# A change to a kernel

A Trainium2 kernel in raw Bass. Each change is traced through the code before it is run; then its result is given, and at the end why.

## The inputs

From the reference program:

~~~python
kernel_name = 'mk_sandwich_d2_jaxref_r8_255d4e'
~~~

The reference program's inputs, by name, type and shape:

~~~text
L0_attn_hidden_states: float32 [2, 1024, 256]
L0_attn_slope_rate: float32 [16, 1, 1]
L0_attn_w_qkv: float32 [6144, 256]
L0_attn_w_gate: float32 [2048, 256]
L0_attn_w_out: float32 [256, 2048]
L0_attn_norm_w: float32 [2048]
L0_ffn_gate_w: float32 [16, 256]
L0_ffn_w_gate_up: float32 [16, 256, 352]
L0_ffn_w_down: float32 [16, 176, 256]
L0_ffn_shared_gate_up: float32 [256, 704]
L0_ffn_shared_down: float32 [352, 256]
L1_attn_Wq: float32 [256, 256]
L1_attn_bq: float32 [256]
L1_attn_Wk: float32 [256, 32]
L1_attn_bk: float32 [32]
L1_attn_Wv: float32 [256, 32]
L1_attn_bv: float32 [32]
L1_attn_Wo: float32 [256, 256]
L1_attn_bo: float32 [256]
L1_ffn_w_gate_up: float32 [2048, 256]
L1_ffn_w_down: float32 [256, 1024]
~~~

## The kernel

This version passes the check below. Parts that the changes do not touch are left out, as marked.

~~~python
import numpy as np
import concourse.bass as bass
from concourse import mybir
from concourse.alu_op_type import AluOpType as ALU
from contextlib import ExitStack
F32 = mybir.dt.float32
F32R = mybir.dt.float32r
BF16 = mybir.dt.bfloat16
I32 = mybir.dt.int32
ACT = mybir.ActivationFunctionType
AX = mybir.AxisListType
P = 128
BATCH, SEQ, HID = 2, 1024, 256
# ... lines 14 to 16 left out
SEG = 512
SEGS = TOK // SEG
TPS = SEG // P
NH, HD = 16, 128
BLK = 32
RMS_EPS, LN_EPS = 1e-6, 1e-5
PAIRS = NH // 2
DMA = 16
def three_passes(nc, out, lhs, rhs, first=True, last=True, skip=False):
    (lh, ll), (rh, rl) = lhs, rhs
    nc.tensor.matmul(out, lh, rh, start=first, stop=False, skip_group_check=skip)
    nc.tensor.matmul(out, lh, rl, start=False, stop=False, skip_group_check=skip)
    return nc.tensor.matmul(out, ll, rh, start=False, stop=last, skip_group_check=skip)
# ... lines 30 to 48 left out
    def banks(self, n, first=0):
# ... lines 50 to 53 left out
class Chain:
    def __init__(self, eng, sem, base=0):
        self.eng, self.sem, self.base, self.n = eng, sem, base, 0
    def step(self, ins):
        self.n += 1
        ins.then_inc(self.sem, 1)
    def link(self, ins):
        self.step(ins)
        self.wait()
    def wait(self):
        self.eng.wait_ge(self.sem, self.base + self.n)
# ... lines 65 to 67 left out
        self.slopes, self.neg, self.cols = c.sb("slopes", [P, NH]), c.sb("neg", [P, NH]), c.sb("cols", [P, 1])
# ... lines 69 to 104 left out
class Norms:
    ROUNDS = SEGS + 2
    def __init__(self, c, keep, tag, y, banks, z_all=None, pool_from=SEGS + 1):
        self.pool_from, self.added, self.z_y_ready = pool_from, c.sem(f"{tag}_added"), c.sem(f"{tag}_z_y")
        self.keep, self.y, self.banks, self.z_all = keep, y, banks, z_all
        sb = lambda n, shape, dt=F32: c.sb(f"{tag}_{n}", shape, dt)
        self.stats, self.mean_var = sb("stats", [P, 2 * TPS, 6]), sb("mean_var", [P, 2 * TPS, 2])
        self.spread, self.root, self.scale, self.shift = (sb(n, [P, 2 * TPS]) for n in ("spread", "root", "scale", "shift"))
        self.z_y = sb("z_y", [P, TPS, HID]) if y is not None else None
        self.z_one = sb("z_x", [P, TPS, HID]) if z_all is None else None
        self.spread_ready, self.root_ready, self.affine_ready, self.z_x_ready, self.turned, self.high, self.low = (
            c.sem(f"{tag}_{n}") for n in ("spread", "root", "affine", "z_x", "turned", "high", "low"))
        self.first = 0 if y is not None else 1
# ... lines 118 to 123 left out
    def dve_round(self, dve, chain, r, y_wait=None, split=True):
        n = r - self.first
        if r <= SEGS:
            if self.y is not None and 1 <= r < self.pool_from:
                xs = self.tiles(self.keep.x, r - 1)
# ... lines 129 to 140 left out
            chain.wait()
            for col, _ in columns:
                chain.step(dve.bn_aggr(self.mean_var[:, col, :], self.stats[:, col, :]))
            chain.wait()
            at = self.span(r)
            dve.tensor_scalar(self.spread[:, at], self.mean_var[:, at, 1], LN_EPS, None, ALU.add).then_inc(self.spread_ready, 1)
        if r >= 2 and split:
            self.dve_low(dve, r - 2)
        if r <= SEGS:
            dve.wait_ge(self.root_ready, n + 1)
            chain.link(dve.reciprocal(self.scale[:, at], self.root[:, at]))
            dve.scalar_tensor_tensor(self.shift[:, at], self.mean_var[:, at, 0], -1.0, self.scale[:, at], ALU.mult, ALU.mult).then_inc(self.affine_ready, 1)
            if self.y is not None and r < SEGS:
# ... lines 154 to 160 left out
                chain.wait()
    def dve_low(self, dve, g):
        for k in range(KT):
            dve.wait_ge(self.high, KT * g + k + 1)
            at = slice(g * SEG, (g + 1) * SEG)
            dve.tensor_tensor(self.keep.xT_lo[:, k, at], self.banks[k][:], self.keep.xT_hi[:, k, at].bitcast(F32),
                              ALU.subtract).then_inc(self.low, 1)
    def pool_add(self, pool, r):
        pool.wait_ge(self.z_y_ready, (r - self.pool_from + 1) * TPS)
        xs = self.tiles(self.keep.x, r - 1)
        pool.tensor_tensor(xs, xs, self.z_y[:], ALU.add).then_inc(self.added, 1)
    def act_root(self, act, r, split=True):
        if r <= SEGS:
            act.wait_ge(self.spread_ready, r - self.first + 1)
            at = self.span(r)
            act.activation(self.root[:, at], self.spread[:, at], ACT.Sqrt).then_inc(self.root_ready, 1)
        if r >= 2 and split:
            self.act_high(act, r - 2)
    def act_high(self, act, g):
        for k in range(KT):
            act.wait_ge(self.turned, KT * g + k + 1)
            act.activation(self.keep.xT_hi[:, k, g * SEG:(g + 1) * SEG], self.banks[k][:], ACT.Copy).then_inc(self.high, 1)
    def act_apply(self, act, r):
        if not 1 <= r <= SEGS:
            return
        act.wait_ge(self.affine_ready, r - self.first + 1)
        for j in range(TPS):
            last = act.activation(self.z_x(r - 1)[:, j, :], self.keep.x[:, (r - 1) * TPS + j, :], ACT.Identity,
                                  scale=self.scale[:, TPS + j:TPS + j + 1], bias=self.shift[:, TPS + j:TPS + j + 1])
# ... lines 190 to 198 left out
class AttentionOutput:
# ... lines 200 to 203 left out
        self.ones_ready, self.sums, self.spread_ready, self.root_ready, self.factor_ready, self.back, self.y_ready = (
            c.sem(n) for n in ("ones", "sums", "spread", "root", "factor", "back", "y_ready"))
    def columns(self, g):
        return slice(g * TPS, (g + 1) * TPS)
    def pe_sums(self, pe, g, banks):
        pe.wait_ge(self.ones_ready, 1)
        for j in range(TPS):
            toks = slice((g * TPS + j) * P, (g * TPS + j + 1) * P)
            last = pe.matmul(banks[0][:, 2 * j:2 * j + 2], self.keep.squares[:, toks], self.ones[:], start=True, stop=True)
        last.then_inc(self.sums, 1)
    def dve_factor(self, dve, g, banks):
        at = self.columns(g)
        dve.wait_ge(self.sums, g + 1)
        dve.tensor_scalar(self.spread[:, at], banks[0][:, 0:2 * TPS].rearrange("p (t a) -> p t a", a=2)[:, :, 0],
                          1.0 / (NH * HD), RMS_EPS, ALU.mult, ALU.add).then_inc(self.spread_ready, 1)
        dve.wait_ge(self.root_ready, g + 1)
        dve.reciprocal(self.factor[:, at], self.root[:, at]).then_inc(self.factor_ready, 1)
    def act_root(self, act, g):
        at = self.columns(g)
        act.wait_ge(self.spread_ready, g + 1)
        act.activation(self.root[:, at], self.spread[:, at], ACT.Sqrt).then_inc(self.root_ready, 1)
    def pe_turn(self, pe, g, banks):
        pe.wait_ge(self.spread_ready, g + 1)
        for half in range(2):
            for i in range(2):
                for f in range(KT):
                    at = slice((2 * half + i) * P, (2 * half + i + 1) * P)
                    last = pe.transpose(banks[half][:, i * HID + f * P:i * HID + (f + 1) * P], self.keep.acc[:, g, f, at], self.keep.ident[:])
            last.then_inc(self.back, 1)
    def act_take(self, act, g, banks):
        act.wait_ge(self.factor_ready, g + 1)
        for half in range(2):
            act.wait_ge(self.back, 2 * g + half + 1)
# ... lines 237 to 240 left out
def linear_attention(nc, keep, x, slope, w_pairs, wout_pairs, norm_w, output, after):
    with Scope(nc, "lin") as c:
        raw = c.sb("raw", [P, KT, 1024])
        w_hi, w_lo = c.sb("w_hi", [P, KT, 1024], F32R), c.sb("w_lo", [P, KT, 1024], F32R)
# ... lines 245 to 254 left out
        bank = c.banks(8)
        sem = c.sem
        raw_in, raw_out_in, norm_sem = sem("raw_in"), sem("raw_out_in"), sem("norm_in")
        w_hi_done, w_lo_done, wo_done, wo_hi_done = sem("w_hi"), sem("w_lo"), sem("wo"), sem("wo_hi")
# ... lines 259 to 272 left out
        COL = {("q", 0): 0, ("k", 0): 1, ("q", 1): 2, ("k", 1): 3, ("g", 0): 4, ("g", 1): 5}
        def pe_pass(pe, hp, first, last_pass=False):
            def project(job, a, to, seg):
                cols = slice(COL[job, a] * P, (COL[job, a] + 1) * P)
                toks = slice(seg * SEG, (seg + 1) * SEG)
# ... lines 278 to 283 left out
            for seg in range(SEGS):
# ... lines 285 to 302 left out
                for b in range(2):
                    if not (first and seg <= 1):
                        pe.wait_ge(acc_sb, 2 * t - 3 + b)
                    for j in range(2):
                        toks = slice(seg * SEG + (2 * b + j) * P, seg * SEG + (2 * b + j + 1) * P)
# ... lines 308 to 323 left out
                for a in range(2):
                    pe.wait_ge(q_sb, 2 * t + 2)
                    pe.wait_ge(k_sb, 2 * t + 2)
                    for j in range(TPS):
                        cols = slice(j * P, (j + 1) * P)
# ... lines 329 to 348 left out
                for a in range(2):
# ... lines 350 to 352 left out
                    for j in range(TPS):
                        cols = slice(j * P, (j + 1) * P)
# ... lines 355 to 372 left out
        def act_split(act, hp):
            act.wait_ge(raw_in, DMA * (hp + 1))
            for f in range(KT):
                act.activation(w_hi[:, f, :], raw[:, f, :], ACT.Copy).then_inc(w_hi_done, 1)
        def act_pass(act, hp, first, last):
            for seg in range(SEGS):
                t = 4 * hp + seg
                start = first and seg == 0
                for a in range(2):
# ... lines 382 to 384 left out
                    act.activation(q[:, a, :], bank[2 * a][:], ACT.Silu).then_inc(q_sb, 1)
                    act.wait_ge(k_mm, 2 * t + 1 + a)
                    act.activation(k[:, a, :], bank[2 * a + 1][:], ACT.Silu).then_inc(k_sb, 1)
                for b in range(2):
                    act.wait_ge(v_mm, 2 * t + 1 + b)
                    act.activation(v[:, 2 * b:2 * b + 2, :, :].rearrange("p c a e -> p (c a e)"), bank[4 + b][:], ACT.Silu).then_inc(v_sb, 1)
                for a in range(2):
# ... lines 392 to 394 left out
                    act.activation(th[:, a, :], bank[6 + a][:], ACT.Tanh, scale=0.5).then_inc(th_sb, 1)
# ... lines 396 to 399 left out
                for a in range(2):
                    act.wait_ge(t_mm, 2 * t + 1 + a)
                    act.activation(kd[:, a, :], bank[a][:], ACT.Copy, scale=k_dec[:, a:a + 1]).then_inc(kd_sb, 1)
# ... lines 403 to 406 left out
                for a in range(2):
                    act.wait_ge(o_mm, 2 * t + 1 + a)
                    act.activation(o[:, a, :], bank[a][:], ACT.Copy).then_inc(o_sb, 1)
# ... lines 410 to 422 left out
        def gate(dve, chain, t):
            for a in range(2):
# ... lines 425 to 429 left out
                dve.tensor_tensor(g_lo[:, a, :], g[:, a, :], g_hi[:, a, :].bitcast(F32), ALU.subtract).then_inc(g_sb, 1)
        def dve_split(dve, hp):
            for f in range(KT):
                dve.wait_ge(w_hi_done, 2 * hp + 1 + f)
                dve.tensor_tensor(w_lo[:, f, :], raw[:, f, :], w_hi[:, f, :].bitcast(F32), ALU.subtract).then_inc(w_lo_done, 1)
        def accumulate(dve, t, seg):
            for f in range(KT):
                dve.wait_ge(w_mm, 2 * t + 1 + f)
                part = keep.acc[:, seg, f, :]
                dve.tensor_tensor(part, part, bank[4 + f][:], ALU.add).then_inc(acc_sb, 1)
        def dve_pass(dve, hp, first, last, chain, norms_chain=None):
            for seg in range(SEGS):
# ... lines 442 to 445 left out
                if seg == 0:
                    two = bass.ds(2 * hp, 2)
                    dve.wait_ge(decays.masked, 2 if first else NH)
# ... lines 449 to 452 left out
                    dve.tensor_scalar(half_norm[:], norm_in[:, two], 0.5, None, ALU.mult).then_inc(heads_sb, 1)
                    dve.wait_ge(heads_sb, hp + 1)
                for a in range(2):
                    dve.wait_ge(q_sb, 2 * t + 1 + a)
                    dve.tensor_tensor(C4(qd[:, a, :]), C4(q[:, a, :]), q_dec[:, a:a + 1, :].broadcast_to([P, TPS, P]),
                                      ALU.mult).then_inc(qd_sb, 1)
                for a in range(2):
                    dve.wait_ge(s_mm, 2 * t + 1 + a)
                    dve.tensor_tensor(C4(st[:, a, :]), C4(bank[2 + a][:]), mask[:, a:a + 1, :].broadcast_to([P, TPS, P]),
                                      ALU.mult).then_inc(st_sb, 1)
# ... lines 463 to 466 left out
                if seg == 0:
# ... lines 468 to 470 left out
                    dve.tensor_tensor(wo_lo[:], raw_out[:], wo_hi[:].bitcast(F32), ALU.subtract).then_inc(wo_done, 1)
                for a in range(2):
                    dve.wait_ge(d_mm, 2 * t + 1 + a)
                    for j in range(n_states(seg)):
# ... lines 475 to 478 left out
                        else:
                            dve.wait_ge(state_sb, states(t, seg, a, j) if j else states(t - 1, seg - 1, a, n_states(seg - 1)))
                            dve.scalar_tensor_tensor(new, state[:, a, j, :], c_dec[:, a:a + 1], grown, ALU.mult, ALU.add).then_inc(state_sb, 1)
                if last and seg:
# ... lines 483 to 485 left out
                    after.dve_round(dve, norms_chain, seg - 1, lambda half: dve.wait_ge(output.y_ready, 2 * seg - 1 + half), split=False)
                if first and seg + 1 < SEGS:
                    norms.dve_low(dve, seg + 1)
                if first and seg + 3 <= SEGS:
# ... lines 490 to 493 left out
        def pool_pass(pool, hp, first):
            for seg in range(SEGS):
                part = keep.squares[:, seg * SEG:(seg + 1) * SEG]
                for a in range(2):
# ... lines 498 to 501 left out
                    pool.tensor_tensor(part, part, sq[:, a, :], ALU.add).then_inc(squares_sb, 1)
                if first and seg == 2:
                    decays.pool_heads(pool, 2, NH)
        STEPS_FIRST, STEPS = 1 + 4 + 6 * (SEGS - 1), 4 + 6 * SEGS
        with nc.Block() as block:
            @block.sync
            def _(sp):
                decays.load(sp, slope)
                tiles = x.rearrange("b (t p) f -> p (b t) f", p=P)
                for g in range(SEGS):
                    at = slice(g * TPS, (g + 1) * TPS)
                    sp.dma_start(keep.x[:, at, :], tiles[:, at, :]).then_inc(x_in[g], DMA)
# ... lines 514 to 553 left out
            def _(act):
                norms.act_root(act, 1)
# ... lines 556 to 558 left out
                norms.act_root(act, 2, split=False)
# ... lines 560 to 574 left out
def allocate(nc, keep, c):
    keep.x = c.sb("x", [P, TT, HID])
# ... lines 577 to 579 left out
def lay_out_linear(w_qkv, w_gate, w_out, norm_w):
# ... lines 581 to 585 left out
    wo = w_out.reshape(HID, PAIRS, 2, HD).transpose(1, 3, 2, 0)
    return {"wp": np.ascontiguousarray(w), "wop": np.ascontiguousarray(wo), "nw": np.ascontiguousarray(norm_w.reshape(NH, HD).T)}
class Affine:
    def __init__(self, c, tag, used):
        sb = lambda n, shape, dt=F32: c.sb(f"{tag}_{n}", shape, dt)
        self.stats, self.mean_var = sb("stats", [P, TPS, 6]), sb("mean_var", [P, TPS, 2])
        self.var, self.scale, self.shift, self.t = (sb(n, [P, TPS]) for n in ("var", "scale", "shift", "t"))
        self.stats_ready, self.ready, self.spread_ready, self.root_ready = (c.sem(f"{tag}_{n}") for n in ("stats", "affine", "spread", "root"))
        self.used, self.power, self.powered = used, sb("power", [P, TPS]), c.sem(f"{tag}_powered")
    def statistics(self, dve, chain, tiles, g, half):
        js = (2 * half, 2 * half + 1)
        for j in js:
            chain.step(dve.bn_stats(self.stats[:, j, :], tiles[:, j, :]))
        chain.wait()
        for j in js:
            if g and j == 0:
                dve.wait_ge(self.ready, g)
            dve.bn_aggr(self.mean_var[:, j, :], self.stats[:, j, :]).then_inc(self.stats_ready, 1)
    def dve_quick_scale(self, dve, chain, g):
        dve.wait_ge(self.stats_ready, TPS * (g + 1))
        dve.tensor_scalar(self.var[:], self.mean_var[:, :, 1], LN_EPS, None, ALU.add).then_inc(self.spread_ready, 1)
        dve.wait_ge(self.root_ready, 1)
        chain.link(dve.reciprocal(self.scale[:], self.t[:]))
        dve.scalar_tensor_tensor(self.shift[:], self.mean_var[:, :, 0], -1.0, self.scale[:], ALU.mult, ALU.mult).then_inc(self.ready, 1)
    def act_root(self, act):
        act.wait_ge(self.spread_ready, 1)
        act.activation(self.t[:], self.var[:], ACT.Sqrt).then_inc(self.root_ready, 1)
    def scale_and_shift(self, eng, chain, g):
        eng.wait_ge(self.stats_ready, TPS * (g + 1))
        chain.step(eng.tensor_scalar(self.t[:], self.mean_var[:, :, 0], -1.0, None, ALU.mult))
        chain.link(eng.tensor_scalar(self.var[:], self.mean_var[:, :, 1], LN_EPS, None, ALU.add))
        if g:
            eng.wait_ge(self.used, g)
        eng.wait_ge(self.powered, 1)
        chain.link(eng.tensor_tensor(self.scale[:], self.var[:], self.power[:], ALU.pow))
        eng.tensor_tensor(self.shift[:], self.t[:], self.scale[:], ALU.mult).then_inc(self.ready, 1)
class AddNorm:
    def __init__(self, c, keep, tag, y, z=None, added=None):
        self.x, self.y = keep.x, y
        self.z = c.sb(f"{tag}_z", [P, TPS, HID])[:] if z is None else z
        self.z_ready, self.added = c.sem(f"{tag}_z"), added or c.sem(f"{tag}_added")
        self.affine = Affine(c, tag, self.z_ready)
    def statistics(self, dve, chain, g, half):
        self.affine.statistics(dve, chain, self.y[:, g * TPS:(g + 1) * TPS, :], g, half)
    def dve_apply(self, dve, chain, g):
        if g:
            dve.wait_ge(self.added, g)
        for j in range(TPS):
            last = dve.tensor_scalar(self.z[:, j, :], self.y[:, g * TPS + j, :], self.affine.mean_var[:, j, 0:1], self.affine.scale[:, j:j + 1],
                                     ALU.subtract, ALU.mult)
            chain.step(last) if j + 1 < TPS else last.then_inc(self.z_ready, 1)
        chain.wait()
    def act_apply(self, act, g):
        act.wait_ge(self.affine.ready, g + 1)
# ... lines 640 to 645 stand in the diff
        eng.tensor_tensor(xs, xs, self.z, ALU.add).then_inc(self.added, 1)
def apply(act, z, tiles, affine):
    for j in range(TPS):
        last = act.activation(z[:, j, :], tiles[:, j, :], ACT.Identity, scale=affine.scale[:, j:j + 1], bias=affine.shift[:, j:j + 1])
    return last
class TurnNorm:
    def __init__(self, c, keep, tag, z):
        self.keep, self.banks, self.z = keep, None, z
        self.z_ready, self.turned, self.high, self.low = (c.sem(f"{tag}_{n}") for n in ("z", "turned", "high", "low"))
        self.affine = Affine(c, tag, self.z_ready)
    def statistics(self, dve, chain, g, half):
        self.affine.statistics(dve, chain, self.keep.x[:, g * TPS:(g + 1) * TPS, :], g, half)
    def act_apply(self, act, g):
        act.wait_ge(self.affine.ready, g + 1)
        if g:
            act.wait_ge(self.turned, KT * g)
        apply(act, self.z, self.keep.x[:, g * TPS:(g + 1) * TPS, :], self.affine).then_inc(self.z_ready, 1)
    def pe_turn(self, pe, g):
        pe.wait_ge(self.z_ready, g + 1)
        for k in range(KT):
            if g:
                pe.wait_ge(self.low, KT * (g - 1) + k + 1)
            for j in range(TPS):
                last = pe.transpose(self.banks[k][:, j * P:(j + 1) * P], self.z[:, j, k * P:(k + 1) * P], self.keep.ident[:])
            last.then_inc(self.turned, 1)
    def act_high(self, act, g):
        for k in range(KT):
            act.wait_ge(self.turned, KT * g + k + 1)
            act.activation(self.keep.xT_hi[:, k, g * SEG:(g + 1) * SEG], self.banks[k][:], ACT.Copy).then_inc(self.high, 1)
    def dve_low(self, dve, g):
        for k in range(KT):
            dve.wait_ge(self.high, KT * g + k + 1)
            at = slice(g * SEG, (g + 1) * SEG)
            dve.tensor_tensor(self.keep.xT_lo[:, k, at], self.banks[k][:], self.keep.xT_hi[:, k, at].bitcast(F32),
                              ALU.subtract).then_inc(self.low, 1)
class Fetched:
    def __init__(self, c, widths, up, down):
        self.widths = widths
        self.raw = up.rearrange("p (k n) -> p k n", k=KT)
        self.raw_d = down.rearrange("p (j f) -> p j f", f=HID)
# ... lines 686 to 688 left out
            sp.dma_start(self.raw[:, f, :], w_up[f * P:(f + 1) * P, :]).then_inc(self.up_in, DMA)
        for j, w in enumerate(self.widths):
            start = sum(self.widths[:j])
            sp.dma_start(self.raw_d[0:w, j, :], w_down[start:start + w, :]).then_inc(self.down_in, DMA)
LOADED_PAD = 16
class SwigluWeights:
    def __init__(self, c, widths, fetched=None):
        J, W = len(widths), sum(widths)
        n_up = KT * 2 * W
        if fetched is None:
            self.loaded = c.sb("loaded", [P, n_up + J * HID + LOADED_PAD])
            fetched = Fetched(c, widths, self.loaded[:, 0:n_up], self.loaded[:, n_up:n_up + J * HID])
        self.raw, self.raw_d, self.up_in, self.down_in, self.load = fetched.raw, fetched.raw_d, fetched.up_in, fetched.down_in, fetched.load
        self.w_lo, self.w_hi = c.sb("w_lo", [P, KT, 2 * W], F32R), c.sb("w_hi", [P, KT, 2 * W], F32R)
        self.d_lo, self.d_hi = c.sb("d_lo", [P, J, HID], F32R), c.sb("d_hi", [P, J, HID], F32R)
        self.up_hi, self.down_hi, self.up_lo, self.down_lo = (c.sem(n) for n in ("up_hi", "down_hi", "up_lo", "down_lo"))
class Swiglu:
    def __init__(self, nc, c, keep, y, banks, widths, start=0, weights=None, place=None):
        self.start = start
        place = place or c
        self.nc, self.keep, self.y, self.bank, self.widths = nc, keep, y, banks, widths
        self.J, self.W = len(widths), sum(widths)
        self.starts = [sum(widths[:j]) for j in range(self.J)]
# ... lines 712 to 717 stand in the diff
        self.h_hi, self.h_lo = place.sb("h_hi", [P, 2, SEG], F32R), place.sb("h_lo", [P, 2, SEG], F32R)
        self.g_mm, self.u_mm, self.down_mm, self.silu_sb, self.h_sb, self.y_sb = (
            c.sem(n) for n in ("g_mm", "u_mm", "down_mm", "silu", "h", "y"))
    def columns(self, j):
        return [slice(b + self.starts[j], b + self.starts[j] + self.widths[j]) for b in (0, self.W)]
    def act_high(self, act, j):
        w = self.widths[j]
        act.wait_ge(self.up_in, KT * DMA)
        for cols in self.columns(j):
            act.activation(self.w_hi[:, :, cols], self.raw[:, :, cols], ACT.Copy).then_inc(self.up_hi, 1)
        act.wait_ge(self.down_in, self.J * DMA)
        act.activation(self.d_hi[0:w, j, :], self.raw_d[0:w, j, :], ACT.Copy).then_inc(self.down_hi, 1)
    def dve_low(self, dve, j):
        w = self.widths[j]
        for i, cols in enumerate(self.columns(j)):
            dve.wait_ge(self.up_hi, 2 * j + i + 1)
# ... lines 734 to 758 stand in the diff
        dve.tensor_tensor(h_lo, h, h_hi.bitcast(F32), ALU.subtract).then_inc(self.h_sb, 1)
# ... lines 760 to 773 stand in the diff
        n, w = (g - self.start) * self.J + j, self.widths[j]
        b = n % 2
        pe.wait_ge(self.h_sb, n + 1)
# ... lines 777 to 785 stand in the diff
        last.then_inc(self.down_mm, 1)
FFN = [P] * 8
def feed_forward(nc, keep, y, before, turn, fetched, out):
    with Scope(nc, "ffn") as c:
# ... lines 790 to 806 stand in the diff
                pool.memset(after.affine.power[:], -0.5).then_inc(after.affine.powered, 1)
                before.affine.scale_and_shift(pool, chain, 1)
                before.add(pool, 1)
                for g in range(SEGS):
                    if g + 1 < SEGS:
                        turn.affine.scale_and_shift(pool, chain, g + 1)
                    if g:
                        after.affine.scale_and_shift(pool, chain, g - 1)
                        after.add(pool, g - 1)
# ... lines 816 to 821 stand in the diff
                net.dve_low(dve, 0)
                turn.dve_low(dve, 0)
                net.dve_low(dve, 1)
                for g in range(SEGS):
                    for j in range(J):
                        if g == 0 and j + 2 < J:
                            net.dve_low(dve, j + 2)
                        net.dve_step(dve, chain, g, j)
                        if j < 2 and g + 1 < SEGS:
                            dve.wait_ge(before.added, g + 2)
                            turn.statistics(dve, chain, g + 1, j)
                        if 2 <= j < 4 and g:
                            dve.wait_ge(net.y_sb, 2 * g)
                            after.statistics(dve, chain, g - 1, j - 2)
                        if j == 4 and g + 1 < SEGS:
# ... lines 837 to 848 stand in the diff
                turn.act_high(act, 0)
                net.act_high(act, 1)
                before.act_apply(act, 1)
                for g in range(SEGS):
                    for j in range(J):
                        if g == 0 and j + 2 < J:
                            net.act_high(act, j + 2)
                        net.act_step(act, g, j)
                        if g + 1 < SEGS:
                            if j == 2:
# ... lines 859 to 872 stand in the diff
                for g in range(SEGS):
                    pe.wait_ge(turn.low, KT * (g + 1))
                    for j in range(J):
                        net.pe_up(pe, g, j)
                        if j >= 2 or g:
                            n = g * J + j - 2
# ... lines 879 to 886 stand in the diff
SLOT_TILES += SLOT_TILES % 2
SLOTS = SLOT_TILES * P
class Router:
    def __init__(self, nc, c, keep, banks, place):
        self.nc, self.keep = nc, keep
        used = [0]
        def placed(*shape):
            n = int(np.prod(shape))
            part = place[:, used[0]:used[0] + n]
            used[0] += n
            return part if len(shape) == 1 else part.rearrange("p (a b) -> p a b", b=shape[1])
        self.logits_bank, self.turned_bank, self.ranks_bank, self.tokens_bank = banks
        self.gate = c.sb("gate", [P, KT, P])
        self.g_hi, self.g_lo = c.sb("g_hi", [P, KT, P], F32R), c.sb("g_lo", [P, KT, P], F32R)
        self.logits_T = c.sb("logits_T", [NE, TPS, P])
        full = lambda n, dt=F32: c.sb(n, [P, TT, NE], dt)
        self.score = keep.squares[:, 0:TT * NE].rearrange("p (t e) -> p t e", e=NE)
        self.key, self.rest, self.one1, self.one2 = (placed(TT, NE) for _ in range(4))
        self.top, self.total, self.best, self.where = (c.sb(n, [P, TT]) for n in ("top", "total", "best", "where"))
        self.chosen = full("chosen", BF16)
        self.before, self.every = c.sb("before", [P, P], BF16), c.sb("every", [P, P], BF16)
        self.rank_first, self.thresholds = c.sb("rank_first", [P, NE]), c.sb("thresholds", [P, NE])
        self.upto, self.counts_over = c.sb("upto", [P, NE, NE]), c.sb("counts_over", [P, NE, NE])
# ... lines 910 to 932 left out
    def pool_constants(self, pool):
        made, upto, before = self.made, self.upto, self.before
        iota = lambda out, pattern, base, mult: pool.iota(out, pattern=pattern, base=base, channel_multiplier=mult,
# ... lines 936 to 956 left out
    def dve_token_one_hot(self, dve, chain, b):
# ... lines 958 to 960 left out
        chain.step(dve.tensor_tensor(self.token_hot[b][:, :, 0, :], self.tile_hot[:], tiles(self.token_tile_no[:]), ALU.mult))
        chain.wait()
        dve.tensor_scalar(self.token_hot[b][:, :, 1, :], self.tile_hot[:], self.part_no[:, 0:1], None, ALU.mult).then_inc(self.token_hot_ready, 1)
# ... lines 964 to 971 left out
    def dve_tokens(self, dve, chain):
        dve.wait_ge(self.tokens_mm, 1)
        chain.link(dve.tensor_scalar(self.token_f[:], self.tokens_bank[:, 0:SLOT_TILES], float(P), None, ALU.mult))
        chain.link(dve.tensor_tensor(self.token_f[:], self.token_f[:], self.tokens_bank[:, SLOT_TILES:2 * SLOT_TILES], ALU.add))
        chain.link(dve.tensor_copy(self.keep.slot_token[:], self.token_f[:]))
    def act_gate(self, act):
        act.wait_ge(self.gate_in, DMA)
        act.activation(self.g_hi[:], self.gate[:], ACT.Copy).then_inc(self.gate_hi, 1)
    def dve_gate(self, dve):
        dve.wait_ge(self.gate_hi, 1)
        dve.tensor_tensor(self.g_lo[:], self.gate[:], self.g_hi[:].bitcast(F32), ALU.subtract).then_inc(self.gate_lo, 1)
    def pe_logits(self, pe, g):
        toks = slice(g * SEG, (g + 1) * SEG)
# ... lines 985 to 988 left out
        for f in range(KT):
            last = three_passes(self.nc, self.logits_bank[:], (self.g_hi[:, f, :], self.g_lo[:, f, :]),
                                (self.keep.xT_hi[:, f, toks], self.keep.xT_lo[:, f, toks]), f == 0, f == KT - 1)
        last.then_inc(self.logits_mm, 1)
    def act_logits(self, act, g):
# ... lines 994 to 996 left out
        act.activation(self.logits_T[:].rearrange("e t p -> e (t p)"), self.logits_bank[0:NE, :], ACT.Copy).then_inc(self.logits_sb, 1)
# ... lines 998 to 1004 left out
    def act_score(self, act, g):
        act.wait_ge(self.logits_T_mm, g + 1)
        act.activation(self.score[:, g * TPS:(g + 1) * TPS, :].rearrange("p t e -> p (t e)"), self.turned_bank[:, 0:TPS * NE],
                       ACT.Copy).then_inc(self.score_in, 1)
    def dve_shift(self, dve, chain):
# ... lines 1010 to 1012 left out
        dve.tensor_tensor(score[:], score[:], self.over_e(top[:]), ALU.subtract).then_inc(self.shifted, 1)
# ... lines 1014 to 1016 left out
    def dve_scores(self, dve, chain):
        score, top, total = self.score, self.top, self.total
        dve.wait_ge(self.exps, 1)
        chain.link(dve.tensor_reduce(total[:], score[:], AX.X, ALU.add))
        chain.link(dve.reciprocal(top[:], total[:]))
        chain.link(dve.tensor_tensor(score[:], score[:], self.over_e(top[:]), ALU.mult))
    def dve_choose(self, dve, chain, n):
# ... lines 1024 to 1028 left out
        chain.link(dve.tensor_tensor(key[:], key[:], self.over_t(self.rank_first[:]), ALU.mult))
        chain.link(dve.tensor_reduce(best[:], key[:], AX.X, ALU.max))
        chain.link(dve.tensor_tensor(one[:], key[:], self.over_e(best[:]), ALU.is_equal))
        if n == 0:
            chain.link(dve.scalar_tensor_tensor(self.rest[:], one[:], -2.0, self.score[:], ALU.mult, ALU.add))
        else:
            dve.tensor_tensor(self.chosen[:], self.one1[:], self.one2[:], ALU.add).then_inc(self.chosen_ready, 1)
    def pe_ranks(self, pe):
        chosen, every, bank = self.chosen, self.every, self.ranks_bank
# ... lines 1038 to 1047 left out
    def dve_slots(self, dve, chain):
# ... lines 1049 to 1055 left out
        chain.link(dve.tensor_reduce(tiles[:], counts_over[:], AX.X, ALU.add))
# ... lines 1057 to 1079 left out
def close_attention_and_route(nc, keep, y, output, norms, w_up, w_down, gate_w, tokens_x, expert_up):
    with Scope(nc, "route") as c:
        bank = c.banks(8)
# ... lines 1083 to 1085 left out
        net = Swiglu(nc, c, keep, y, bank, SHARED, weights=keep.shared)
        router = Router(nc, c, keep, (bank[4], bank[5], bank[6], bank[7]), net.weights.loaded)
        stored, own = c.sem("stored"), c.sem("own")
        L = SEGS - 1
        J = net.J
        STEPS = [(g, j) for g in range(SHARED_EARLY) for j in range(J)]
        with nc.Block() as block:
            @block.sync
            def _(sp):
# ... lines 1095 to 1099 left out
                for g in range(SEGS):
                    sp.wait_ge(norms.z_x_ready, g + 1)
                    at = slice(g * TPS, (g + 1) * TPS)
                    sp.dma_start(tiles[:, at, :], normed[:, at, :]).then_inc(stored, DMA)
                sp.wait_ge(stored, SEGS * DMA)
# ... lines 1105 to 1108 left out
            def _(dve):
# ... lines 1110 to 1114 left out
                norms.dve_round(dve, chain, L, lambda half: dve.wait_ge(output.y_ready, 2 * L + half + 1), split=False)
# ... lines 1116 to 1189 left out
def experts(nc, keep, w_down, tokens_x, sorted_y):
    with Scope(nc, "experts") as c:
# ... lines 1192 to 1198 left out
        X = 4
        xs, xT, silu, h, hT, ys = tiles(X, HID), tiles(2, KT * P), tiles(2, INNER), tiles(2, INNER), tiles(2, 2 * P), tiles(X, HID)
        xT = [a.rearrange("p (k t) -> p k t", k=KT) for a in xT]
        hT = [a[0:IH, :].rearrange("p (i t) -> p i t", i=2) for a in hT]
        bank = c.banks(8)
        down_in = c.sem("down_in")
        xs_in, stored = keep.xs_in, [c.sem(f"stored{b}") for b in range(X)]
        x_turned, xT_sb, gu_mm, silu_sb, h_sb, h_turned, hT_sb, y_mm, ys_sb = (
            c.sem(n) for n in ("x_turned", "xT", "gu_mm", "silu", "h", "h_turned", "hT", "y_mm", "ys"))
        N = SLOT_TILES
        with nc.Block() as block:
            @block.sync
            def _(sp):
                for e in range(NE):
                    sp.dma_start(down_w[:, e], w_down[e]).then_inc(down_in, DMA)
                for i in range(N):
                    sp.wait_ge(ys_sb, i + 1)
                    sp.dma_start(sorted_y[i * P:(i + 1) * P, :], ys[i % X][:]).then_inc(stored[i % X], DMA)
                for b in range(X):
                    sp.wait_ge(stored[b], len(range(b, N, X)) * DMA)
# ... lines 1219 to 1281 left out
            def _(act):
                def copy_x(i):
                    act.wait_ge(x_turned, i + 1)
                    act.activation(xT[i % 2][:].rearrange("p k t -> p (k t)"), bank[i % 2][:, 0:HID], ACT.Copy).then_inc(xT_sb, 1)
                copy_x(0)
                copy_x(1)
                for i in range(N):
# ... lines 1289 to 1291 left out
                    act.activation(silu[i % 2][:], bank[2 + i % 2][:, 0:INNER], ACT.Silu).then_inc(silu_sb, 1)
# ... lines 1293 to 1295 left out
            def _(dve):
                for i in range(N + 2):
                    if 1 <= i <= N:
# ... lines 1299 to 1302 left out
                        dve.tensor_copy(hT[n % 2][:].rearrange("p k t -> p (k t)"), bank[4 + n % 2][0:IH, 0:HID]).then_inc(hT_sb, 1)
                    if i < N:
                        dve.wait_ge(silu_sb, i + 1)
                        if i >= 2:
                            dve.wait_ge(h_turned, i - 1)
                        dve.tensor_tensor(h[i % 2][:], silu[i % 2][:], bank[2 + i % 2][:, INNER:2 * INNER], ALU.mult).then_inc(h_sb, 1)
                    if i >= 2:
                        n = i - 2
                        dve.wait_ge(y_mm, n + 1)
                        if n >= X:
                            dve.wait_ge(stored[n % X], n // X * DMA)
                        dve.tensor_copy(ys[n % X][:], bank[6 + n % 2][:, 0:HID]).then_inc(ys_sb, 1)
def moe_keep(keep, c):
# ... lines 1316 to 1322 left out
    keep.stored, keep.last_added = c.sem("stored"), c.sem("last_added")
# ... lines 1324 to 1327 left out
WH, WD, WG, WIN = 16, 16, 2, 32
# ... lines 1329 to 1332 left out
GD = WG * WD
RR = REP // 4
class WindowWeights:
# ... lines 1336 to 1342 left out
    def sp_load(self, sp, w):
# ... lines 1344 to 1350 left out
        for to, source in loads:
            sp.dma_start(to, source).then_inc(self.arrived, DMA)
    def pool_zero(self, pool):
        pool.memset(self.wkv[:], 0.0).then_inc(self.zero, 1)
    def act_high(self, act):
        act.wait_ge(self.arrived, self.loads * DMA)
        act.activation(self.wkv_hi[:], self.wkv[:], ACT.Copy).then_inc(self.split_hi, 1)
        act.activation(self.wq_hi[:], self.wq[:], ACT.Copy).then_inc(self.split_hi, 1)
    def dve_low(self, dve):
        for n, (whole, hi, lo) in enumerate(((self.wkv, self.wkv_hi, self.wkv_lo), (self.wq, self.wq_hi, self.wq_lo))):
            dve.wait_ge(self.split_hi, n + 1)
            dve.tensor_tensor(lo[:], whole[:], hi[:].bitcast(F32), ALU.subtract).then_inc(self.split_lo, 1)
USED_TILES = (SEQ // 32 * 16 + 16 + P - 1) // P
TAIL_ROWS = (SEQ // 32 * 16 + 16) % P
PER_BATCH = TT // BATCH
class GroupNorm:
    def __init__(self, c, tag, keep, y, tiles, z, turned, power, by_tile=False, by_dve=()):
        self.keep, self.y, self.tiles, self.n, self.power = keep, y, tiles, len(tiles), power
# ... lines 1369 to 1371 left out
        self.stats, self.mean_var = ({k: sb(f"{n}_{k}", [P, self.n, w]) for k in kinds} for n, w in (("stats", 6), ("mean_var", 2)))
        self.minus, self.spread, self.scale, self.shift = ({k: sb(f"{n}_{k}", [P, self.n]) for k in kinds} for n in ("minus", "spread", "scale", "shift"))
        self.known, self.affine_ready, self.z_ready = ({k: c.sem(f"{tag}_{n}_{k}") for k in kinds} for n in ("known", "affine", "z"))
        self.added, self.turned, self.high, self.low = (c.sem(f"{tag}_{n}") for n in ("added", "turned", "high", "low"))
# ... lines 1376 to 1397 left out
    def dve_apply(self, dve, k, tiles, done):
        dve.wait_ge(self.affine_ready[k], 1)
        for i in tiles:
            dve.tensor_scalar(self.part(k, i), self.source(k)[:, self.tiles[i], :], self.mean_var[k][:, i, 0:1], self.scale[k][:, i:i + 1],
                              ALU.subtract, ALU.mult).then_inc(done, 1)
    def act_apply(self, act, k, tiles):
        act.wait_ge(self.affine_ready[k], 2)
        for i in tiles:
            act.activation(self.part(k, i), self.source(k)[:, self.tiles[i], :], ACT.Identity,
                           scale=self.scale[k][:, i:i + 1], bias=self.shift[k][:, i:i + 1]).then_inc(self.z_ready[k], 1)
    def add(self, eng):
        eng.wait_ge(self.z_ready["y"], self.n)
        for first in range(0, self.n, TPS):
            count = min(TPS, self.n - first)
            xs = self.keep.x[:, self.tiles[first]:self.tiles[first] + count, :]
            eng.tensor_tensor(xs, xs, self.z["y"][first // TPS][:, 0:count, :], ALU.add).then_inc(self.added, 1)
# ... lines 1414 to 1421 left out
    def dve_x_by_tile(self, dve, chain):
        for i in range(self.n + 1):
            if i < self.n:
                dve.wait_ge(self.z_ready["y"], i + 1)
                xs = self.keep.x[:, self.tiles[i], :]
# ... lines 1427 to 1436 left out
    def columns(self):
        first = self.tiles[0] * P
# ... lines 1439 to 1452 left out
    def act_high(self, act, banks):
        at, _ = self.columns()
# ... lines 1455 to 1462 left out
    def dve_low(self, dve, banks):
        at, _ = self.columns()
# ... lines 1465 to 1467 left out
    def dve_low_tail(self, dve, bank):
        at = self.columns()[1]
# ... lines 1470 to 1473 left out
def window_attention(nc, keep, y, weights, before, turn, fetched, w):
    with Scope(nc, "tail") as c:
# ... lines 1476 to 1479 left out
        bank = c.banks(8)
# ... lines 1481 to 1489 left out
        power, powered, table = sb("power", [P, USED_TILES]), c.sem("powered"), sb("table", [P, 1])
# ... lines 1491 to 1511 left out
        s_mm, most_sb, less_sb, prob_sb, t_mm, pT_sb, o_mm, raw_o_sb, inv_sb, o_sb, y_mm, y_sb = (
            c.sem(n) for n in ("s_mm", "most", "less", "prob", "t_mm", "pT", "o_mm", "raw_o", "inv", "o", "y_mm", "y_done"))
        k_moved, q_moved = keep.k_moved, [c.sem(f"q_moved{n}") for n in range(BATCH * RR)]
        HALF = USED // 2
# ... lines 1516 to 1533 left out
        def value_blocks(b):
            for half in range(2):
                for g in range(WG):
                    at = (half * WG + g) * WIN
# ... lines 1538 to 1540 left out
        with nc.Block() as block:
            @block.sync
            def _(sp):
                weights.sp_load(sp, w)
                sp.wait_ge(k_zero, 1)
                for b in range(BATCH):
                    sp.wait_ge(kv_sb, 2 * b + 2)
                    for half in range(2):
                        for g in range(WG):
                            at = b * 2 * GD + half * GD + g * WD
# ... lines 1551 to 1604 left out
            def _(dve):
# ... lines 1606 to 1618 left out
                def arrange(n, part):
                    dve.wait_ge(q_moved[n], 8 * DMA)
                    to, source = arranged(n, part)
# ... lines 1622 to 1704 left out
            def _(act):
# ... lines 1706 to 1730 left out
                def arrange(n, part):
                    act.wait_ge(q_moved[n], 8 * DMA)
                    to, source = arranged(n, part)
# ... lines 1734 to 1804 left out
            def _(pe):
                def project(to, w_hi, w_lo, cols, b, n):
                    toks = slice(b * SEQ + n * HALF, b * SEQ + (n + 1) * HALF)
# ... lines 1808 to 1846 left out
                for i in range(NJ + 7):
                    if i < NJ:
# ... lines 1849 to 1857 left out
                        for j in range(4):
                            at = slice((mq * 4 + j) * WIN, (mq * 4 + j + 1) * WIN)
# ... lines 1860 to 1911 left out
def build_program(nc, a, out, tokens_x, sorted_y):
    keep = Keep()
    with Scope(nc, "keep") as whole:
# ... lines 1915 to 1917 left out
        with Scope(nc, "linear_out") as c:
# ... lines 1919 to 1921 left out
            after = Norms(c, keep, "after", y, None, normed)
# ... lines 1923 to 1932 left out
                before, turn = AddNorm(c_window, keep, "before", y), TurnNorm(c_window, keep, "turn", c_window.sb("turn_z", [P, TPS, HID])[:])
# ... lines 1934 to 1958 left out
~~~

## The check

Each version is built for the chip and then run in the instruction-level simulator with its race detector on. The run must end, and the outputs must be finite and agree with the reference within bounds. A version can fail by a data race, a semaphore race, a deadlock, NaN or inf, wrong values, a read of memory that it has not written, or a refusal by the build. The simulator fills memory that was never written with NaN and refuses most reads of bytes that still belong to an earlier tile.

## Change 1, to the kernel above

~~~diff
--- before.py
+++ after.py
@@ -640,6 +640,29 @@
         if g:
             act.wait_ge(self.added, g)
         apply(act, self.z, self.y[:, g * TPS:(g + 1) * TPS, :], self.affine).then_inc(self.z_ready, 1)
+    def dve_spread_half(self, dve, g, h):
+        a, at = self.affine, slice(2 * h, 2 * h + 2)
+        dve.wait_ge(a.stats_ready, TPS * g + 2 * h + 2)
+        dve.tensor_scalar(a.var[:, at], a.mean_var[:, at, 1], LN_EPS, None, ALU.add).then_inc(a.spread_ready, 1)
+    def pool_scale_first(self, pool):
+        a = self.affine
+        pool.wait_ge(a.spread_ready, 1)
+        pool.tensor_tensor(a.scale[:, 0:2], a.var[:, 0:2], a.power[:, 0:2], ALU.pow).then_inc(a.root_ready, 1)
+    def act_root_second(self, act):
+        a = self.affine
+        act.wait_ge(a.spread_ready, 2)
+        act.activation(a.t[:, 2:4], a.var[:, 2:4], ACT.Sqrt).then_inc(a.root_ready, 1)
+    def dve_finish_half(self, dve, chain, g, h):
+        a = self.affine
+        dve.wait_ge(a.root_ready, h + 1)
+        if h:
+            chain.link(dve.reciprocal(a.scale[:, 2:4], a.t[:, 2:4]))
+        dve.wait_ge(self.added, g + h)
+        for j in range(2 * h, 2 * h + 2):
+            chain.step(dve.tensor_scalar(self.z[:, j, :], self.y[:, g * TPS + j, :], a.mean_var[:, j, 0:1], a.scale[:, j:j + 1], ALU.subtract, ALU.mult))
+        chain.wait()
+        xs = self.x[:, g * TPS + 2 * h:g * TPS + 2 * h + 2, :]
+        dve.tensor_tensor(xs, xs, self.z[:, 2 * h:2 * h + 2, :], ALU.add).then_inc(self.added, 1)
     def add(self, eng, g):
         eng.wait_ge(self.z_ready, g + 1)
         xs = self.x[:, g * TPS:(g + 1) * TPS, :]
@@ -712,6 +735,7 @@
         J, W = self.J, self.W
         self.weights = w = weights or SwigluWeights(c, widths)
         self.split_before = False
+        self.parts = {g: (g * TPS, TPS) for g in range(SEGS)}
         self.raw, self.raw_d, self.w_lo, self.w_hi, self.d_lo, self.d_hi = w.raw, w.raw_d, w.w_lo, w.w_hi, w.d_lo, w.d_hi
         self.up_in, self.down_in, self.up_hi, self.down_hi, self.up_lo, self.down_lo = w.up_in, w.down_in, w.up_hi, w.down_hi, w.up_lo, w.down_lo
         self.silu, self.h = c.sb("silu", [P, 2, SEG]), c.sb("h", [P, 2, SEG])
@@ -734,25 +758,30 @@
             dve.tensor_tensor(self.w_lo[:, :, cols], self.raw[:, :, cols], self.w_hi[:, :, cols].bitcast(F32), ALU.subtract).then_inc(self.up_lo, 1)
         dve.wait_ge(self.down_hi, j + 1)
         dve.tensor_tensor(self.d_lo[0:w, j, :], self.raw_d[0:w, j, :], self.d_hi[0:w, j, :].bitcast(F32), ALU.subtract).then_inc(self.down_lo, 1)
+    def tokens(self, g):
+        first, count = self.parts[g]
+        return slice(first * P, (first + count) * P), slice(0, count * P)
     def act_step(self, act, g, j):
         n, w = (g - self.start) * self.J + j, self.widths[j]
         b = n % 2
+        _, wide = self.tokens(g)
         act.wait_ge(self.g_mm, n + 1)
         if n >= 2:
             act.wait_ge(self.h_sb, n - 1)
-        act.activation(self.silu[0:w, b, :], self.bank[b][0:w, :], ACT.Silu).then_inc(self.silu_sb, 1)
+        act.activation(self.silu[0:w, b, wide], self.bank[b][0:w, wide], ACT.Silu).then_inc(self.silu_sb, 1)
     def act_output(self, act, g):
         act.wait_ge(self.down_mm, (g - self.start + 1) * self.J)
-        for i in range(2):
-            t = g * TPS + 2 * i
-            act.activation(self.y[:, t:t + 2, :].rearrange("p t f -> p (t f)"), self.bank[4 + i][:], ACT.Copy).then_inc(self.y_sb, 1)
+        first, count = self.parts[g]
+        for t in range(first, first + count, 2):
+            act.activation(self.y[:, t:t + 2, :].rearrange("p t f -> p (t f)"), self.bank[4 + t % TPS // 2][:], ACT.Copy).then_inc(self.y_sb, 1)
     def dve_step(self, dve, chain, g, j):
         n, w = (g - self.start) * self.J + j, self.widths[j]
         b = n % 2
-        h, h_hi, h_lo = (a[0:w, b, :] for a in (self.h, self.h_hi, self.h_lo))
+        _, wide = self.tokens(g)
+        h, h_hi, h_lo = (a[0:w, b, wide] for a in (self.h, self.h_hi, self.h_lo))
         dve.wait_ge(self.silu_sb, n + 1)
         dve.wait_ge(self.u_mm, n + 1)
-        chain.link(dve.tensor_tensor(h, self.silu[0:w, b, :], self.bank[2 + b][0:w, :], ALU.mult))
+        chain.link(dve.tensor_tensor(h, self.silu[0:w, b, wide], self.bank[2 + b][0:w, wide], ALU.mult))
         if n >= 2:
             dve.wait_ge(self.down_mm, n - 1)
         chain.link(dve.tensor_copy(h_hi, h))
@@ -760,14 +789,14 @@
     def pe_up(self, pe, g, j):
         n, w = (g - self.start) * self.J + j, self.widths[j]
         b = n % 2
-        toks = slice(g * SEG, (g + 1) * SEG)
+        toks, wide = self.tokens(g)
         if g == self.start and not self.split_before:
             pe.wait_ge(self.up_lo, 2 * j + 2)
         if n >= 2:
             pe.wait_ge(self.h_sb, n - 1)
         for cols, to, sem in zip(self.columns(j), (self.bank[b], self.bank[2 + b]), (self.g_mm, self.u_mm)):
             for f in range(KT):
-                last = three_passes(self.nc, to[0:w, :], (self.w_hi[:, f, cols], self.w_lo[:, f, cols]),
+                last = three_passes(self.nc, to[0:w, wide], (self.w_hi[:, f, cols], self.w_lo[:, f, cols]),
                                     (self.keep.xT_hi[:, f, toks], self.keep.xT_lo[:, f, toks]), f == 0, f == KT - 1)
             last.then_inc(sem, 1)
     def pe_down(self, pe, g, j):
@@ -777,9 +806,10 @@
         if g == self.start and not self.split_before:
             pe.wait_ge(self.down_lo, j + 1)
         if g > self.start and j == 0:
-            pe.wait_ge(self.y_sb, 2 * (g - self.start))
-        for t in range(TPS):
-            to = self.bank[4 + t // 2][:, t % 2 * HID:(t % 2 + 1) * HID]
+            pe.wait_ge(self.y_sb, 2 * min(g - self.start, SEGS - 1 - self.start))
+        first, count = self.parts[g]
+        for t in range(count):
+            to = self.bank[4 + (first + t) % TPS // 2][:, t % 2 * HID:(t % 2 + 1) * HID]
             toks = slice(t * P, (t + 1) * P)
             last = three_passes(self.nc, to, (self.h_hi[0:w, b, toks], self.h_lo[0:w, b, toks]), (self.d_hi[0:w, j, :], self.d_lo[0:w, j, :]),
                                 j == 0 and t % 2 == 0, j == self.J - 1, skip=True)
@@ -790,17 +820,20 @@
         bank = c.banks(8)
         net = Swiglu(nc, c, keep, y, bank, FFN, weights=SwigluWeights(c, FFN, fetched))
         turn.banks = bank[6:8]
+        LAST = SEGS - 1
+        net.parts[LAST], net.parts[LAST + 1] = (LAST * TPS, 2), (LAST * TPS + 2, 2)
         after = AddNorm(c, keep, "after", y, keep.spare, keep.last_added)
         own, pool_own, stored = c.sem("own"), c.sem("pool_own"), keep.stored
         J = net.J
         with nc.Block() as block:
             @block.sync
             def _(sp):
-                for g in range(SEGS):
+                for g in range(SEGS + 1):
                     sp.wait_ge(after.added, g + 1)
-                    at = slice(g * TPS, (g + 1) * TPS)
+                    first, count = net.parts[g]
+                    at = slice(first, first + count)
                     sp.dma_start(out[:, at, :], keep.x[:, at, :]).then_inc(stored, DMA)
-                sp.wait_ge(stored, SEGS * DMA)
+                sp.wait_ge(stored, (SEGS + 1) * DMA)
             @block.gpsimd
             def _(pool):
                 chain = Chain(pool, pool_own)
@@ -816,6 +849,7 @@
                     if g + 2 < SEGS:
                         before.affine.scale_and_shift(pool, chain, g + 2)
                         before.add(pool, g + 2)
+                after.pool_scale_first(pool)
             @block.vector
             def _(dve):
                 chain = Chain(dve, own)
@@ -837,12 +871,18 @@
                             turn.dve_low(dve, g + 1)
                         if 5 <= j < 7 and g + 2 < SEGS:
                             before.statistics(dve, chain, g + 2, j - 5)
-                for half in range(2):
-                    dve.wait_ge(net.y_sb, 2 * SEGS - 1 + half)
-                    after.statistics(dve, chain, SEGS - 1, half)
-                after.affine.dve_quick_scale(dve, chain, SEGS - 1)
-                after.dve_apply(dve, chain, SEGS - 1)
-                after.add(dve, SEGS - 1)
+                for j in range(J):
+                    net.dve_step(dve, chain, SEGS, j)
+                    if j == 3:
+                        dve.wait_ge(net.y_sb, 2 * LAST + 1)
+                        after.statistics(dve, chain, LAST, 0)
+                        after.dve_spread_half(dve, LAST, 0)
+                    if j == 5:
+                        after.dve_finish_half(dve, chain, LAST, 0)
+                dve.wait_ge(net.y_sb, 2 * LAST + 2)
+                after.statistics(dve, chain, LAST, 1)
+                after.dve_spread_half(dve, LAST, 1)
+                after.dve_finish_half(dve, chain, LAST, 1)
             @block.scalar
             def _(act):
                 net.act_high(act, 0)
@@ -859,14 +899,18 @@
                                 turn.act_apply(act, g + 1)
                             if j == 3:
                                 turn.act_high(act, g + 1)
-                        if j == 4 and g:
+                        if j == (4 if g < LAST else J - 1) and g:
                             after.act_apply(act, g - 1)
                         if j == 1 and g:
                             net.act_output(act, g - 1)
                         if j == 7 and g + 2 < SEGS:
                             before.act_apply(act, g + 2)
-                net.act_output(act, SEGS - 1)
-                after.affine.act_root(act)
+                for j in range(J):
+                    net.act_step(act, SEGS, j)
+                    if j == 1:
+                        net.act_output(act, LAST)
+                net.act_output(act, SEGS)
+                after.act_root_second(act)
             @block.tensor
             def _(pe):
                 turn.pe_turn(pe, 0)
@@ -879,8 +923,12 @@
                             net.pe_down(pe, n // J, n % J)
                         if j == 3 and g + 1 < SEGS:
                             turn.pe_turn(pe, g + 1)
+                for j in range(J):
+                    net.pe_up(pe, SEGS, j)
+                    n = SEGS * J + j - 2
+                    net.pe_down(pe, n // J, n % J)
                 for j in (J - 2, J - 1):
-                    net.pe_down(pe, SEGS - 1, j)
+                    net.pe_down(pe, SEGS, j)
 NE, TOP, INNER = 16, 2, 176
 IH = INNER // 2
 SLOT_TILES = (TOP * TOK + NE * (P - 1)) // P
~~~

### Trace

1. The hunks, in order.
 - AddNorm gains `dve_spread_half`, `pool_scale_first`, `act_root_second` and `dve_finish_half`. They touch `var`, `scale`, `t`, `z`, `x`, and the semaphores `spread_ready`, `root_ready`, `added`.
 - Swiglu gains `parts` and `tokens(g)`. `act_step`, `dve_step` and `pe_up` work on `wide` columns.
 - `act_output` picks its bank from the tile number.
 - `pe_down` caps its `y_sb` wait and also picks its bank from the tile.
 - `feed_forward` sets parts 3 and 4 to (12, 2) and (14, 2), with five stores.
 - Pool gets one more instruction. The DVE, ACT and PE tails get another round of J = 8 steps, and ACT's `after.act_apply(2)` moves to j = 7.

2. Constants: SEGS = 2048/512 = 4, TPS = 4, J = 8, LAST = 3. Default `parts[g] = (4g, 4)` gives tokens 512g to 512g+512 and wide 0:512, as before. In the ffn, part 3 is tokens 1536:1792 and part 4 is 1792:2048, both wide 0:256. They cover the last segment once. `turn.low >= 16` is taken at g = 3, and PE reaches part 4 later on the same queue, so its xT bytes are complete.

3. Do the down banks match? `(first + t) % TPS // 2` for g < 3 gives 0,0,1,1, so banks 4,4,5,5. Part 3 has tiles 12, 13: bank 4, column halves 0 and 1. Part 4 has tiles 14, 15: 14%4//2 = 1 and 15%4//2 = 1, so bank 5, halves 0 and 1. `act_output` takes t = 12 from `4 + 0` and t = 14 from `4 + 1`. The start flag falls at t = 0, j = 0 in each part, once per bank. The Trainium skill's PSUM page says it clears the bits of that whole bank, so t = 1 then overwrites where the bit is clear. The banks agree.

4. Can part 4 overwrite bank 5 before ACT has read it? Its last reader is `act_output(2)`, which brings `y_sb` to 6. For g = 4, min(4, 3) = 3, so PE waits for 6. Part 3 also waits for 6. Bank 4 is read by `act_output(3)` only after `down_mm >= 32`, and later PE down writes go to bank 5. No conflict. For another Swiglu with g at most 3, the min returns g − start, unchanged.

5. The PE tail: j = 0 and 1 issue n = 30, 31, which are (3,6), (3,7). j = 2 gives n = 32, (4,0); j = 7 gives n = 37. The final two are n = 38, 39. All 40 occur once, and `act_output(4)` waits for 40. In the tail, `pe_up` n = 32 waits `h_sb >= 31`, and DVE n = 32 waits `down_mm >= 31`, i.e. down 30, issued right after up 32. The rhythm of earlier rounds continues.

6. Is there a cycle at the DVE's j = 3 stop? It waits for `y_sb >= 7`. ACT issues that after act step n = 33, which needs `h_sb >= 32`. Down 31 needs `h_sb >= 32` too and sits behind up 33, whose wait is the same 32. DVE has already finished n = 35, which needs silu 36. ACT reaches that after `act_output(3)`, whose wait needs only 32. No cycle.

7. The first half's statistics: `statistics(.., 3, 0)` waits `ready >= 3`. Pool calls `after.scale_and_shift` for 0, 1, 2 at g = 1, 2, 3, giving three increments. Group 2 needs `stats_ready >= 12`, from DVE at g = 3, j = 2 and 3. After the wait, `mean_var`, `var` and `t` have no remaining pool reader. `stats_ready` becomes 14, and the spread waits 12+0+2 = 14. `var[:, 0:2]` is written and `spread_ready` = 1.

8. May pool overwrite `scale[:, 0:2]` while ACT still applies group 2? Pool's previous work is `after.add(pool, 2)`, with `z_ready >= 3`, the end of `act_apply(2)`. That apply, at (3,7) on ACT, waits only `ready >= 3` and `added >= 2`, both reachable, and precedes the ACT tail. Closed. The power slice was memset by pool and waited through `powered`. Pow on pool is the operation already used.

9. Can `root_ready` be filled by the wrong engine? Pool makes increment 1. ACT's needs `spread_ready >= 2`, and DVE issues that spread only after `dve_finish_half(3, 0)` has passed `root_ready >= 1`. Hence 1 always means pool's, and 2 means both. The second `spread_ready` increment is likewise after pool's wait was met. No semaphore race.

10. `dve_finish_half(3, 0)`: `added >= 3` means pool has finished reading `z` and adding x for group 2. z[:, 0:2] is written by two chained steps, `chain.wait()` covers the read, and `added` becomes 4. x tiles 12, 13 were last written by `before.add(3)`; DVE waited for `before.added >= 4` at g = 2. ACT's `turn.act_apply(3)` read them before `act_output(3)` on its FIFO queue, and `y_sb` 7 follows it. Closed.

11. Second half: `y_sb >= 8` covers tiles 14, 15. `stats_ready` becomes 16 and the spread waits 12+2+2 = 16. ACT takes Sqrt of var[:, 2:4] into t[:, 2:4], all written. `reciprocal` writes scale[:, 2:4]; its old ACT readers are covered through `added >= 3`, and the link orders the following scalar reads, as the Trainium skill's VectorE page demands for a same-engine read-after-write. `added >= 4` is DVE's own count, then 5.

12. SP waits 1..5. Waits 4 and 5 release tiles 12:14 and 14:16, which the DVE finished respectively. `stored` must reach 80 from five DMAs. DVE writes 14:16 while 12:14 is stored, on disjoint bytes.

13. `h`, `silu` and the hi/lo buffers use wide 0:256 in writer and readers alike, with the same n-based guards; stale columns 256:512 are never read. Up banks 0..3 restart with f == 0 on the columns read. Statistics and normalisation are per token, so the split into halves by itself changes no values.

14. Forecast: nothing was found open. The riskiest access is pool's write of `scale[:, 0:2]` behind ACT's moved apply, closed by `eng.wait_ge(self.z_ready, g + 1)` in `after.add(pool, 2)`. Hidden uses of `keep.stored` remain unseen. A pass is expected.

Verdict before the run: it passes the check (chance of passing: 91 in 100).

### Result

The version passed the check. It also gave the right result on a Trainium2 chip.

## Why change 1 passed

A near version deadlocked:

~~~text
DeadlockException: Deadlock detected!
simulate(): machine quiescent with 41 timeline(s) still parked — deadlock:
  core 0 I-10192: parked on SemWait { wait: SyncWait { sync_type: semaphore, id: 230, ant_name: Some("ffn_silu"), wait_mode: sem_ge_imm, wait_value: Some(38), wait_reg: None }, receive_overhead_ns: 11 }
  core 0 I-10473: parked on SemWait { wait: SyncWait { sync_type: semaphore, id: 199, ant_name: Some("ffn_after_spread"), wait_mode: sem_ge_imm, wait_value: Some(1), wait_reg: None }, receive_overhead_ns: 8 }
[cut]
~~~

From that version to this one (the hunks that bear on the fault; one other is left out):

~~~diff
--- before.py
+++ after.py
@@ -641,14 +641,21 @@
             act.wait_ge(self.added, g)
         apply(act, self.z, self.y[:, g * TPS:(g + 1) * TPS, :], self.affine).then_inc(self.z_ready, 1)
-    def act_root_half(self, act, h):
-        at = slice(2 * h, 2 * h + 2)
-        act.wait_ge(self.affine.spread_ready, h + 1)
-        act.activation(self.affine.t[:, at], self.affine.var[:, at], ACT.Sqrt).then_inc(self.affine.root_ready, 1)
-    def dve_finish_half(self, dve, chain, g, h):
+    def dve_spread_half(self, dve, g, h):
         a, at = self.affine, slice(2 * h, 2 * h + 2)
         dve.wait_ge(a.stats_ready, TPS * g + 2 * h + 2)
         dve.tensor_scalar(a.var[:, at], a.mean_var[:, at, 1], LN_EPS, None, ALU.add).then_inc(a.spread_ready, 1)
+    def pool_scale_first(self, pool):
+        a = self.affine
+        pool.wait_ge(a.spread_ready, 1)
+        pool.tensor_tensor(a.scale[:, 0:2], a.var[:, 0:2], a.power[:, 0:2], ALU.pow).then_inc(a.root_ready, 1)
+    def act_root_second(self, act):
+        a = self.affine
+        act.wait_ge(a.spread_ready, 2)
+        act.activation(a.t[:, 2:4], a.var[:, 2:4], ACT.Sqrt).then_inc(a.root_ready, 1)
+    def dve_finish_half(self, dve, chain, g, h):
+        a = self.affine
         dve.wait_ge(a.root_ready, h + 1)
-        chain.link(dve.reciprocal(a.scale[:, at], a.t[:, at]))
+        if h:
+            chain.link(dve.reciprocal(a.scale[:, 2:4], a.t[:, 2:4]))
         dve.wait_ge(self.added, g + h)
         for j in range(2 * h, 2 * h + 2):
@@ -843,4 +850,5 @@
                         before.affine.scale_and_shift(pool, chain, g + 2)
                         before.add(pool, g + 2)
+                after.pool_scale_first(pool)
             @block.vector
             def _(dve):
@@ -869,8 +877,10 @@
                         dve.wait_ge(net.y_sb, 2 * LAST + 1)
                         after.statistics(dve, chain, LAST, 0)
+                        after.dve_spread_half(dve, LAST, 0)
                     if j == 5:
                         after.dve_finish_half(dve, chain, LAST, 0)
                 dve.wait_ge(net.y_sb, 2 * LAST + 2)
                 after.statistics(dve, chain, LAST, 1)
+                after.dve_spread_half(dve, LAST, 1)
                 after.dve_finish_half(dve, chain, LAST, 1)
             @block.scalar
@@ -900,8 +910,6 @@
                     if j == 1:
                         net.act_output(act, LAST)
-                    if j == 4:
-                        after.act_root_half(act, 0)
                 net.act_output(act, SEGS)
-                after.act_root_half(act, 1)
+                after.act_root_second(act)
             @block.tensor
             def _(pe):
~~~

The place most easily broken is the DVE/ACT handshake in the tail. In the near version ACT ran `after.act_root_half(act, 0)` at j == 4, after step n = 36, and so waited for `spread_ready` 1. The only producer of that increment sat inside `dve_finish_half`, called at j == 5 after `net.dve_step` n = 37, which waits for `silu_sb` 38. ACT issues silu 38 only in its own j == 5 step, behind the stuck wait. The message prints both ends: `ffn_silu` at 38 and `ffn_after_spread` at 1. It does not name the engines; the code does.

Here `after.dve_spread_half(dve, LAST, 0)` stands at j == 3, behind n = 35, `y_sb` 7 and the wait for `ready` 3 in `statistics`, which Pool meets with `scale_and_shift` for group 2. Pool turns the spread into `scale[:, 0:2]` and gives `root_ready` 1. ACT's sole spread wait, in `after.act_root_second(act)`, follows all its steps and `act_output(act, SEGS)`. DVE's j == 5 wait for `root_ready` 1 thus needs Pool alone, and Pool's earlier work needs nothing from ACT later than its (3,7) apply, which precedes the tail. The rule comes from the code: each queue is in order, so a wait must not stand ahead of work that its own producer needs.

The trace in hindsight. The forecast was right. Step 6 cleared the DVE stop at j == 3 correctly, and step 9 ordered the two `root_ready` increments. No step asked whether DVE's j == 5 wait for `root_ready` can be met while ACT still owes silu steps; steps 8 and 9 hold most of the facts. Step 14 called the `scale[:, 0:2]` write riskiest, and its closing line does hold.

Step 2 is false: "`turn.low >= 16` is taken at g = 3". `turn.banks = bank[6:8]` and HID 256 over P 128 give KT = 2, so KT * 4 is 8. The conclusion stands.

The pass settles, in this run, step 14's doubt on `keep.stored`.

To carry over. When a tail round splits work between in-order engines, list for each new wait which earlier instructions on the producer's queue must finish, and check that none of them needs something the waiting engine issues later.
